# A change to a kernel

A Trainium2 kernel in raw Bass. Each change is traced through the code before it is run; then its result is given, and at the end why.

## The inputs

From the reference program:

~~~python
kernel_name = 'mk_vit_tower_d1_tok_img256_r4_731083'
~~~

The reference program's inputs, by name, type and shape:

~~~text
x: float32 [64, 1, 224, 224]
L0_tok_weight: float32 [1600, 64]
L0_tok_bias: float32 [64]
L0_attn_w_qkv: float32 [192, 64]
L0_attn_b_qkv: float32 [192]
L0_attn_w_proj: float32 [64, 64]
L0_attn_b_proj: float32 [64]
L0_attn_scale: float32 []
L0_attn_riem_scale: float32 []
L0_attn_grassman_scale: float32 []
L0_attn_bn_gamma: float32 [24]
L0_attn_bn_beta: float32 [24]
L0_attn_bn_mean: float32 [24]
L0_attn_bn_var: float32 [24]
L0_attn_conv_w: float32 [8, 24]
L0_attn_conv_b: float32 [8]
L0_ffn_router_w1: float32 [64, 32]
L0_ffn_router_b1: float32 [32]
L0_ffn_router_w2: float32 [32, 6]
L0_ffn_router_b2: float32 [6]
L0_ffn_expert_w1: float32 [6, 64, 64]
L0_ffn_expert_b1: float32 [6, 64]
L0_ffn_expert_w2: float32 [6, 64, 64]
L0_ffn_expert_b2: float32 [6, 64]
L0_ffn_expert_w3: float32 [6, 64, 64]
L0_ffn_expert_b3: float32 [6, 64]
~~~

## The kernel

This version passes the check below. Parts that the changes do not touch are left out, as marked.

~~~python
from contextlib import ExitStack
import concourse.bass as bass
from concourse import mybir
B, IMG = 64, 224
PH, PW, SH, SW = 64, 25, 64, 12
NH = (IMG - PH) // SH + 1
NW = (IMG - PW) // SW + 1
N = NH * NW
C, H = 64, 8
D = C // H
E, RH = 6, 32
EPS = 1e-5
PAIRS = B // 2
COLS = PAIRS * N
GROUPS = 4
GP = PAIRS // GROUPS
GN = GP * N
# ... lines 18 to 20 left out
HI = H * NI
QM = (QB + 1) * NI
XW = SW * (NW - 1) + PW + 1
SP = GP // 2
SN = SP * N
STEPS = 2 * GROUPS
STRIPS = SP * NH
# ... lines 28 to 34 left out
TT = 2 * N
T2 = PAIRS // 2
BP = PAIRS // 2
BT = T2 // 2
EW = 2 * E
# ... lines 40 to 42 left out
def _columns():
    at, where = 0, {}
    for name, n in [("tok", WO * C), ("vec", 32),
                    ("ident", 128), ("eye64", 64), ("center", 128), ("avg", 128), ("headmask", H), ("eye8", D * D),
# ... lines 47 to 57 left out
def vit_tower_kernel(nc, x, wpack, out):
# ... lines 59 to 64 left out
    with ExitStack() as ctx:
        def sb(name, shape, dtype=f32):
            return ctx.enter_context(nc.sbuf_tensor(name, shape, dtype))
        PS = ctx.enter_context(nc.psum_tensor("banks", [128, 8 * 512], f32))
        bank = [PS[:, 512 * i:512 * (i + 1)] for i in range(8)]
# ... lines 70 to 72 left out
        def w(name, rows=128):
            a, b = COL[name]
            return W[0:rows, a:b]
# ... lines 76 to 84 left out
        VBD = sb("vbd", [128, PAIRS * H * 2 * (D + 1)])
# ... lines 86 to 91 left out
        on = [sb(f"heads{u}", [128, 128]) for u in range(2)]
# ... lines 93 to 98 left out
        kbd = KBD[:, :].rearrange("p (a k n) -> p a k n", a=PAIRS, k=2)
        vbd = VBD[:, :].rearrange("p (a h g d) -> p a h g d", a=PAIRS, h=H, g=2)
        def raw(e, half):
            return pixels_sb[0][64 * half:64 * half + 64, (e % RAWS) * XG:(e % RAWS + 1) * XG]
        def phases(e, half):
            a = (2 * (e % ROWS) + half) * RG
            return pixels_sb[1][:, a:a + RG].rearrange("p (u a j) -> p u a j", u=PHASES, a=STRIPS)
        at = [0]
        def part(b, n):
            a = at[0]
            at[0] += n
            assert at[0] <= (RAWS * XG, ROWS * 2 * RG + PAD)[b], at[0]
            return pixels_sb[b][:, a:a + n]
        qk_tok = [part(0, 4 * 128) for _ in range(2)]
        gmask = [part(0, 4 * C) for _ in range(2)]
        cgram = part(0, D * 32)
        atop = part(0, D * 32)
        aug = part(0, 4 * D * 3 * D)
        etmp = part(0, 4 * D * 2 * D)
# ... lines 118 to 123 stand in the diff
        at[0] = 0
        h1 = [part(0, GN) for _ in range(2)]
        h2 = [part(0, 3 * GN) for _ in range(4)]
        outt = [part(0, GN) for _ in range(2)]
        osb = part(0, T2 * 2 * C)
        at[0] = 0
        er = [part(1, 3 * 2 * NC4 * N) for _ in range(2)]
        tb = [part(1, 2 * NC4 * N) for _ in range(2)]
        pts = [part(1, H * QM) for _ in range(2)]
        rmax = [part(1, 8) for _ in range(2)]
        rmaxc = [part(1, 8) for _ in range(2)]
        rsum = [part(1, 16) for _ in range(2)]
        rh = part(1, 2 * GN)
        lg = part(1, 2 * GN)
        whl = part(1, T2 * 2 * EW)
        NR = 2 * E * BT
        rt = [part(1, NR) for _ in range(7)]
        r1 = [part(1, 2 * BT) for _ in range(4)]
        S = {n: ctx.enter_context(nc.semaphore(n)) for n in """
            w_embed w_rest pix0_0 pix1_0 pix0_1 pix1_1 pix0_2 pix1_2 pix0_3 pix1_3 pix0_4 pix1_4 pix0_5 pix1_5 pix0_6 pix1_6 pix0_7 pix1_7 even0 odd0 even1 odd1 raw_pads embed gelu_done prep sqv
            xc_done sq_done cen_mm var_mm std_done rcp_done xn_done
# ... lines 145 to 151 stand in the diff
            erows_done w1h_done w1l_done x_high x_low l1 h1_done l2 h2_done spread scaled third outt_done out_tr tiles_out stored
            """.split()}
        block = ctx.enter_context(nc.Block())
        outf = out[:, :, :].rearrange("b n c -> (b n) c")
        def gcols(g):
            return slice(g * GN, (g + 1) * GN)
        def spread_bank(n, j):
            return bank[(4, 6, 7)[j] if n >= 4 else 4]
        def output_bank(g):
            return bank[0 if g == GROUPS - 1 else 5]
        def x_parts(g, half):
            a = (2 * (g % 2) + half) * GN
            return xhl[:, a:a + GN]
        def slot(buf, g):
            return buf[:, (g % 2) * GN:(g % 2 + 1) * GN]
        def strips_in(queue, e, half):
            if e >= RAWS:
                queue.wait_ge(S[f"even{half}"], e - RAWS + 1)
                queue.wait_ge(S[f"odd{half}"], e - RAWS + 1)
            dst = raw(e, half).rearrange("p (a c) -> p a c", a=STRIPS)
            b0 = half * PAIRS + e * SP
            for i in range(NH):
                src = x[b0:b0 + SP, 0, i * SH:i * SH + PH, 0:XW].rearrange("b r c -> r b c")
                queue.dma_start(dst[:, i:STRIPS:NH, 0:XW], src).then_inc(S[f"pix{half}_{e}"], 16)
# ... lines 176 to 199 left out
        def _(pool):
# ... lines 201 to 219 left out
            pool.memset(bdm, 0.0).then_inc(S["zero_bdm"], 1)
            def keys(b):
                for g in (2 * b, 2 * b + 1):
                    pool.wait_ge(S["k_done"], g + 1)
                pool.wait_ge(S["q_done"], 2 * b + 2)
                pool.wait_ge(S["zero_bdm"], 1)
                if b == 1:
                    pool.wait_ge(S["kbd_k"], 2)
                    pool.wait_ge(S["atop_mm"], 1)
                for k, src in enumerate((q_sb, k_sb)):
                    pool.tensor_copy(atop.rearrange("p (n a k) -> p a n k", n=D, k=2)[:, :, :, k],
                                     src[:, b * 2 * GN:(b + 1) * 2 * GN].rearrange("p (a n) -> p a n", n=N)[:, :, 0:D])\
                        .then_inc(S["atop_cp"], 1)
                pool.wait_ge(S["atop_cp"], 2 * b + 2)
                for g in (2 * b, 2 * b + 1):
                    pool.tensor_copy(kbd[:, g * GP:(g + 1) * GP, 0, :],
                                     k_sb[:, gcols(g)].rearrange("p (a n) -> p a n", n=N)).then_inc(S["kbd_k"], 1)
            def block_queries(s, u, wait):
                if wait:
                    pool.wait_ge(S["dots"], s - 1)
                qv = q_sb[:, ds(s * N, QB * NI)].rearrange("p (c i) -> p c i", i=NI)
                pool.tensor_tensor(qbd[u][:, :].rearrange("p (c h i) -> p c h i", c=QB, h=H),
# ... lines 242 to 247 stand in the diff
            pool.wait_ge(S["w_rest"], 16)
            for s in range(2):
                block_queries(s, s, False)
            for s in range(2, 10):
                block_queries(s, s % 2, True)
            pool.tensor_copy(erows[:, :].rearrange("p (e c) -> p e c", e=EW),
                             w("erow", 2 * EW).unsqueeze(2).to_broadcast([2 * EW, EW, C])).then_inc(S["erows_done"], 1)
            pool.tensor_copy(w1h[:, :], w("w1")).then_inc(S["w1h_done"], 1)
            pool.wait_ge(S["w1h_done"], 1)
            pool.tensor_tensor(w1l[:, :], w("w1"), w1h[:, :].bitcast(f32), ALU.subtract).then_inc(S["w1l_done"], 1)
            pool.wait_ge(S["erows_done"], 1)
# ... lines 259 to 264 stand in the diff
        @block.scalar
        def _(act):
            def squares_ln(g, tag=""):
                act.wait_ge(S[f"xc{tag}_done"], g + 1)
                if g >= 2:
                    act.wait_ge(S[f"var{tag}_mm"], g - 1)
                nc.scalar.activation(slot(sq, g), slot(xc, g), ACT.Square).then_inc(S[f"sq{tag}_done"], 1)
            def std_ln(g, first_bank, tag=""):
                act.wait_ge(S[f"var{tag}_mm"], g + 1)
                if g >= 2:
                    act.wait_ge(S[f"xn{tag}_done"], g - 1)
                nc.scalar.activation(slot(rstd, g), bank[first_bank + g % 2][:, 0:GN], ACT.Sqrt,
                                     bias=vec("eps")).then_inc(S[f"std{tag}_done"], 1)
            def act_copy(dst, src):
                return nc.scalar.activation(dst, src, ACT.Copy)
            def shift(e):
                to_phases(act, act_copy, e, 1, 0)
            def gelu(g):
                act.wait_ge(S["embed"], 2 * g + 2)
                nc.scalar.activation(h_sb[:, gcols(g)], bank[g % 2][:, 0:GN], ACT.Gelu,
# ... lines 285 to 292 left out
            def tokens(t):
# ... lines 294 to 296 left out
                nc.scalar.activation(qk_tok[t % 2][0:N, :], bank[t % 2][0:N, :], ACT.Copy).then_inc(S["qk_tok_done"], 1)
                act.wait_ge(S["v_mm"], t + 1)
                for half in range(2):
                    r = slice(64 * half, 64 * half + N)
                    nc.scalar.activation(vbd[r, 2 * t:2 * t + 2, :, half, 0:D],
                                         bank[2 + t % 2][r, 0:2 * C].rearrange("p (a h d) -> p a h d", a=2, d=D),
                                         ACT.Copy).then_inc(S["v_tok_done"], 1)
# ... lines 304 to 306 left out
            def grass_keys(b):
                for g in (2 * b, 2 * b + 1):
                    act.wait_ge(S["kp_mm"], g + 1)
                    nc.scalar.activation(kbd[:, g * GP:(g + 1) * GP, 1, :],
                                         bank[4 + 2 * b + g % 2][:, 0:GN].rearrange("p (a n) -> p a n", n=N),
                                         ACT.Copy).then_inc(S["kp_done"], 1)
# ... lines 313 to 357 left out
            def squares(s, u, wait):
# ... lines 359 to 364 left out
                nc.scalar.activation(e, src.rearrange("p g (c k n) -> p g c k n", k=2, n=N)[:, :, :, 0, :],
                                     ACT.Copy).then_inc(S["sq3"], 1)
                nc.scalar.activation(r, src, ACT.Square).then_inc(S["sq3"], 1)
            def exponentials(s, u, wait):
# ... lines 369 to 371 left out
                dst = pr[u][:, :].rearrange("p (c g n) -> p (c g) n", g=2, n=64)[:, :, 0:N]
                nc.scalar.activation(dst, tb[u].rearrange("p (a n) -> p a n", n=N),
                                     ACT.Exp).then_inc(S["exp_s"], 1)
            def keys_out(s, u, wait):
# ... lines 376 to 378 left out
                nc.scalar.activation(pts[u][0:64 + N, :].rearrange("p (h x i) -> p x h i", h=H, i=NI)[:, 0:QB],
                                     bank[4][0:64 + N, 0:QB * HI].rearrange("p (x h i) -> p x h i", x=QB, h=H),
                                     ACT.Copy).then_inc(S["pt_s"], 1)
# ... lines 382 to 387 left out
            def step(s, u, steady=False):
                if steady or 3 <= s < PAIRS + 3:
                    keys_out(s - 3, 1 - u, steady or s >= 5)
                if steady or 2 <= s < PAIRS + 2:
                    exponentials(s - 2, u, steady or s >= 4)
                if steady or s >= 5:
                    heads_out(s - 5)
                if steady or s < PAIRS:
                    squares(s, u, steady or s >= 2)
            def x_high(g):
# ... lines 398 to 400 left out
                for half in range(2):
                    r = slice(64 * half, 64 * half + 64)
                    nc.scalar.activation(x_parts(g, half)[r], q_sb[r, gcols(g)], ACT.Copy).then_inc(S["x_high"], 1)
# ... lines 404 to 418 left out
            def weights_out(b):
                for g in (2 * b, 2 * b + 1):
# ... lines 421 to 423 left out
                    nc.scalar.activation(slot(wt, g), bank[6 + g % 2][0:2 * EW, 0:GN],
                                         ACT.Copy).then_inc(S["wt_done"], 1)
            def expert_part(n, j):
                if j < 3:
                    m = 3 * n + j
                    act.wait_ge(S["l1"], m + 1)
                    if m >= 2:
                        act.wait_ge(S["l2"], m - 1)
                    nc.scalar.activation(h1[m % 2], bank[m % 2][:, 0:GN], ACT.Relu,
                                         bias=vec(f"b1_{j}")).then_inc(S["h1_done"], 1)
                if j >= 1:
                    m = 3 * n + j - 1
                    act.wait_ge(S["l2"], m + 1)
                    if n >= 4:
                        act.wait_ge(S["third"], 3 * (n // 2 - 1))
                    nc.scalar.activation(h2[n % 4][:, (j - 1) * GN:j * GN], bank[2 + m % 2][:, 0:GN], ACT.Relu,
                                         bias=vec(f"b2_{j - 1}")).then_inc(S["h2_done"], 1)
            def tiles_out(g):
                act.wait_ge(S["out_tr"], g + 1)
                nc.scalar.activation(osb[0:TT, g * 8 * C:(g + 1) * 8 * C], output_bank(g)[0:TT, 0:8 * C],
                                     ACT.Copy).then_inc(S["tiles_out"], 1)
            for s in range(6):
# ... lines 446 to 454 stand in the diff
                    squares_ln(0, "2")
                    squares_ln(1, "2")
                elif s == 22:
                    std_ln(0, 6, "2")
                    std_ln(1, 6, "2")
                elif s == 26:
                    x_high(0)
                    x_high(1)
                    router_hidden(0)
                elif s == 27:
                    router_logits(0)
                elif s == 28:
                    router_exp(0, 0)
                elif s == 30:
                    router_exp(0, 1)
                elif s == 32:
                    weights_out(0)
                elif s == PAIRS + 2:
                    for j in range(4):
                        expert_part(0, j)
            for n in range(1, 8):
                for j in range(4):
# ... lines 477 to 480 left out
                    elif (n, j) == (1, 3):
                        std_ln(2, 6, "2")
                        std_ln(3, 6, "2")
                    elif (n, j) == (2, 3):
                        x_high(2)
                        router_hidden(1)
                    elif (n, j) == (3, 2):
                        x_high(3)
                    elif (n, j) in ((3, 1), (5, 1)):
                        tiles_out(n // 2 - 1)
                    elif (n, j) == (3, 0):
                        router_logits(1)
                    elif (n, j) == (4, 0):
                        router_exp(1, 0)
                    elif (n, j) == (4, 3):
                        router_exp(1, 1)
                    elif (n, j) == (6, 0):
# ... lines 498 to 501 left out
        def _(dve):
            count = {}
            def link(ins, name):
                count[name] = count.get(name, 0) + 1
                ins.then_inc(S[name], 1)
                dve.wait_ge(S[name], count[name])
# ... lines 508 to 521 left out
            def scale_ln(g, dst, tag=""):
                dve.wait_ge(S[f"rcp{tag}_done"], 2 * (g + 1))
                nc.vector.tensor_tensor(dst[:, gcols(g)], slot(xc, g), slot(rstd, g), ALU.mult).then_inc(S[f"xn{tag}_done"], 1)
            def normalise_ln(g, dst, tag=""):
                reciprocal_ln(g, tag)
                scale_ln(g, dst, tag)
            def gram_blocks(t):
                dve.wait_ge(S["gram_mm"], t + 1)
                gm = gmask[t % 2][:, :].rearrange("p (a h d) -> p a h d", a=4, h=H)
                if t >= 2:
                    dve.wait_ge(S["cgram_done"], t - 1)
                nc.vector.tensor_tensor(gm, bank[6 + t % 2][:, 0:4 * C].rearrange("p (a h d) -> p a h d", a=4, d=D),
                                        w("headmask").unsqueeze(1).unsqueeze(3).to_broadcast([128, 4, H, D]),
                                        ALU.mult).then_inc(S["gmask_done"], 1)
# ... lines 536 to 539 left out
                nc.vector.tensor_reduce(cgram.rearrange("p (d a) -> p a d", d=D)[:, c:c + 4, :],
                                        gm.rearrange("p a h d -> p a d h"), AX, ALU.add).then_inc(S["cgram_done"], 1)
# ... lines 542 to 549 left out
            def qr_load(b):
                if b == 0:
                    dve.wait_ge(S["w_rest"], 16)
                nc.vector.tensor_copy(A[:, :, :, 2 * D:3 * D],
                                      w("eye8").rearrange("p (d c) -> p d c", d=D).unsqueeze(1)
                                      .to_broadcast([128, 4, D, D])).then_inc(S["aug_done"], 1)
# ... lines 556 to 562 left out
            def eliminate(j):
                m = D - 1 - j
                link(nc.vector.reciprocal(rc, A[:, :, j, j]), "elim")
                link(nc.vector.tensor_tensor(lrow[:, :, 0:m], A[:, :, j, j + 1:D],
                                             rc.unsqueeze(2).to_broadcast([128, 4, m]), ALU.mult), "elim")
                tmp = etmp[:, 0:4 * m * 16].rearrange("p (h i c) -> p h i c", h=4, i=m)
                link(nc.vector.tensor_tensor(tmp, lrow[:, :, 0:m].unsqueeze(3).to_broadcast([128, 4, m, 16]),
                                             A[:, :, j:j + 1, j + 1:j + 17].to_broadcast([128, 4, m, 16]), ALU.mult), "elim")
                rows = A[:, :, j + 1:D, j + 1:j + 17]
                link(nc.vector.tensor_tensor(rows, rows, tmp, ALU.subtract), "elim")
            def qr_scale(b):
# ... lines 574 to 577 left out
                link(nc.vector.reciprocal(small[:, 32:64], small[:, 32:64]), "elim")
                rs = small[:, 32:64].rearrange("p (h d) -> p h d", h=4)
                both = A[:, :, :, D:3 * D]
                link(nc.vector.tensor_tensor(both, both, rs.unsqueeze(3).to_broadcast([128, 4, D, 2 * D]), ALU.mult), "elim")
            def signs(j):
                tjj = A[:, :, j, D + j]
                link(nc.vector.tensor_scalar(u_[:, :, j], tjj, 0.0, -2.0, ALU.is_ge, ALU.mult), "lu")
                if j == D - 1:
                    return
                m = D - 1 - j
                link(nc.vector.scalar_tensor_tensor(npv, u_[:, :, j], 1.0, tjj, ALU.add, ALU.subtract), "lu")
                link(nc.vector.reciprocal(nrc, npv), "lu")
                link(nc.vector.tensor_tensor(lc[:, :, 0:m], A[:, :, j, D + j + 1:2 * D],
                                             nrc.unsqueeze(2).to_broadcast([128, 4, m]), ALU.mult), "lu")
                tmp = etmp[:, 0:4 * m * m].rearrange("p (h k i) -> p h k i", h=4, k=m)
                link(nc.vector.tensor_tensor(tmp, A[:, :, j + 1:D, D + j].unsqueeze(3).to_broadcast([128, 4, m, m]),
                                             lc[:, :, 0:m].unsqueeze(2).to_broadcast([128, 4, m, m]), ALU.mult), "lu")
                tr = A[:, :, j + 1:D, D + j + 1:2 * D]
                link(nc.vector.tensor_tensor(tr, tr, tmp, ALU.add), "lu")
            def signed_inverse(b):
                link(nc.vector.tensor_scalar(sg, small[:, 96:128], 1.0, None, ALU.add), "lu")
                if b == 1:
                    dve.wait_ge(S["sel_mm"], 1)
                nc.vector.tensor_tensor(linv.rearrange("p (h j c) -> p h j c", h=4, j=D), A[:, :, :, 2 * D:3 * D],
                                        sg.rearrange("p (h d) -> p h d", h=4).unsqueeze(3).to_broadcast([128, 4, D, D]),
# ... lines 603 to 612 stand in the diff
                    nc.vector.tensor_tensor(prods[:, j * 256:(j + 1) * 256].rearrange("p (h c a) -> p h c a", h=4, c=D),
# ... lines 614 to 620 stand in the diff
                                             prods[:, 0:256].rearrange("p (h c a) -> p h c a", h=4, c=D),
                                             prods[:, 256:512].rearrange("p (h c a) -> p h c a", h=4, c=D),
                                             ALU.add), "mstep")
# ... lines 624 to 631 stand in the diff
                        r = slice(64 * half, 64 * half + 64)
                        dst = bdm[r, g * GP * 128:(g + 1) * GP * 128].rearrange("p (a c) -> p a c", c=128)
                        nc.vector.tensor_tensor(dst[:, :, 64 * half:64 * half + 64].rearrange("p a (h c) -> p a h c", c=D),
                                                z[r, g * GP:(g + 1) * GP, :].unsqueeze(2).to_broadcast([64, GP, H, D]),
                                                w("headmask")[r].unsqueeze(1).unsqueeze(3).to_broadcast([64, GP, H, D]),
                                                ALU.mult).then_inc(S["bd_done"], 1)
            shift(0)
            shift(1)
            shift(2)
            shift(3)
            center(0, 2)
            shift(4)
            normalise_ln(0, n_sb)
            center(1, 2)
            shift(5)
            dve.wait_ge(S["sqv"], 1)
            dve.wait_ge(S["w_rest"], 16)
            link(nc.vector.reciprocal(mixc[0:HI, 3:6], mixc[0:HI, 0:3]), "prep")
            link(nc.vector.tensor_tensor(mixc[0:HI, 6:9], mixc[0:HI, 3:6], vec("gamma_0", HI, 3), ALU.mult), "prep")
            link(nc.vector.tensor_tensor(mixc[0:HI, 9:12], mixc[0:HI, 6:9], vec("scale_0", HI, 3), ALU.mult), "prep")
            link(nc.vector.tensor_tensor(mixc[0:HI, 12:15], mixc[0:HI, 6:9], vec("mean_0", HI, 3), ALU.mult), "prep")
            link(nc.vector.tensor_tensor(mixc[0:HI, 0:3], vec("beta_0", HI, 3), mixc[0:HI, 12:15], ALU.subtract), "prep")
# ... lines 654 to 657 left out
            for k in range(3):
                cw = w("conv", HI)[:, k * HI:(k + 1) * HI]
                for r in range(2):
                    link(nc.vector.tensor_scalar(convw[r * HI:(r + 1) * HI, k * HI:(k + 1) * HI], cw, mixc[0:HI, 9 + k:10 + k],
                                                 None, ALU.mult), "prep")
# ... lines 663 to 683 left out
            dve.wait_ge(S["cvec_mm"], 1)
            link(nc.vector.tensor_tensor(mixc[0:HI, 15:16], bank[4][0:HI, 508:509], vec("conv_b", HI), ALU.add), "cvec")
            link(nc.vector.tensor_copy(mixc[HI:2 * HI, 15:16], mixc[0:HI, 15:16]), "cvec")
            signed_inverse(0)
            gram_blocks(BT + 3)
            q_times_k(0)
            gram_blocks(BT + 4)
            gram_blocks(BT + 5)
            block_m(0)
            gram_blocks(BT + 6)
            gram_blocks(BT + 7)
            cvec = mixc[:, 15:16]
            def row_max(s, u, wait):
# ... lines 697 to 702 left out
                nc.vector.tensor_scalar(rmaxc[u], rmax[u], cvec, None, ALU.add).then_inc(S["rmaxc_s"], 1)
                dve.wait_ge(S["rmaxc_s"], s + 1)
                nc.vector.scalar_tensor_tensor(tb[u].rearrange("p (r a n) -> p r a n", r=2, n=N), a, cvec,
                                               rmaxc[u].rearrange("p (r a) -> p r a", r=2).unsqueeze(3)
                                               .to_broadcast([128, 2, 4, N]),
                                               ALU.add, ALU.subtract).then_inc(S["sub_s"], 1)
            def normalise(s, u, wait):
# ... lines 710 to 712 left out
                o = bank[5][0:64 + N, 0:H * (D + 1)].rearrange("p (h g d) -> p g h d", g=2, d=D + 1)
                rv = rsum[u][0:64 + N, 0:H].rearrange("p (g h) -> p g h", g=2)
                nc.vector.reciprocal(rv, o[:, :, :, D]).then_inc(S["rsum_s"], 1)
                dve.wait_ge(S["rsum_s"], s + 1)
                for k in range(2):
                    r = slice(64 * k, 64 * k + N)
                    nc.vector.tensor_tensor(on[u][r, :].rearrange("p (g k h d) -> p g k h d", g=2, k=2, d=D)[:, :, k],
                                            o[r, :, :, 0:D], rv[r].unsqueeze(3).to_broadcast([N, 2, H // 2, D]),
                                            ALU.mult).then_inc(S["on_s"], 1)
            def step(s, u, steady=False, between=None):
                if between is not None:
                    between()
                if steady or 1 <= s < PAIRS + 1:
                    row_max(s - 1, 1 - u, steady or s >= 3)
                if steady or 3 <= s < PAIRS + 3:
                    normalise(s - 3, 1 - u, steady or s >= 4)
            def x_low(g):
                for half in range(2):
                    r, other = slice(64 * half, 64 * half + 64), slice(64 * (1 - half), 64 * (1 - half) + 64)
# ... lines 732 to 734 left out
            def residual(b):
                for g in (2 * b, 2 * b + 1):
                    dve.wait_ge(S["proj_mm"], g + 1)
                    nc.vector.scalar_tensor_tensor(k_sb[:, gcols(g)], bank[6 + g % 2][:, 0:GN], vec("bproj"),
                                                   h_sb[:, gcols(g)], ALU.add, ALU.add).then_inc(S["h_attn"], 1)
            def v3(a):
                return a[0:TT, :].rearrange("p (t e) -> p t e", e=E)
            def bc(a):
                return a[0:TT, :].unsqueeze(2).to_broadcast([TT, 2 * BT, E])
            def link_r(ins):
                link(ins, "route")
            pv, rank, ge = v3(rt[2]), v3(rt[3]), v3(rt[6])
            def route_logits(b):
# ... lines 748 to 752 left out
                assert count["route"] == b * ROUTE_ALL + ROUTE_LOGITS
            def route_rank(b, part):
                if part == 1:
# ... lines 756 to 759 left out
                link_r(nc.vector.tensor_tensor(v3(rt[2]), v3(rt[1]), bc(r1[1]), ALU.mult))
                rank_shifts(1, 3)
            def rank_shifts(lo, hi):
                for s in range(lo, hi):
                    link_r(nc.vector.tensor_tensor(ge[:, :, s:E], pv[:, :, 0:E - s], pv[:, :, s:E], ALU.is_ge))
                    link_r(nc.vector.tensor_tensor(rank[:, :, s:E], rank[:, :, s:E], ge[:, :, s:E], ALU.add))
                    link_r(nc.vector.scalar_tensor_tensor(rank[:, :, 0:E - s], rank[:, :, 0:E - s], 1.0,
                                                          ge[:, :, s:E], ALU.add, ALU.subtract))
            def route_top(b):
# ... lines 769 to 771 left out
                assert count["route"] == b * ROUTE_ALL + ROUTE_TOP
            def route_weights(b):
                link_r(nc.vector.tensor_scalar(rt[3][0:TT, :], rt[3][0:TT, :], 2.0, None, ALU.is_lt))
                dve.wait_ge(S["route_exp"], 2 * b + 2)
                link_r(nc.vector.tensor_tensor(rt[6][0:TT, :], rt[5][0:TT, :], rt[3][0:TT, :], ALU.mult))
                link_r(nc.vector.reduce_sum(r1[3][0:TT, :], v3(rt[6]), AX))
                link_r(nc.vector.reciprocal(r1[0][0:TT, :], r1[3][0:TT, :]))
                link_r(nc.vector.tensor_tensor(v3(rt[0]), v3(rt[6]), bc(r1[0]), ALU.mult))
                dst = whl[0:TT, b * BT * 2 * EW:(b + 1) * BT * 2 * EW].rearrange("p (t k e) -> p t k e", k=2, e=EW)
# ... lines 781 to 783 left out
                link_r(nc.vector.tensor_scalar(tv, wv, 4097.0, None, ALU.mult))
                link_r(nc.vector.tensor_tensor(dv, tv, wv, ALU.subtract))
                link_r(nc.vector.tensor_tensor(dst[:, :, 0, :], tv, dv, ALU.subtract))
                link_r(nc.vector.tensor_tensor(dst[:, :, 1, :], wv, dst[:, :, 0, :], ALU.subtract))
                assert count["route"] == (b + 1) * ROUTE_ALL
            def scale(n, j):
# ... lines 790 to 792 left out
                nc.vector.tensor_tensor(a, a, spread_bank(n, j)[:, 0:GN], ALU.mult).then_inc(S["scaled"], 1)
            def add_residual(g):
                dve.wait_ge(S["third"], 3 * (g + 1))
                if g >= 2:
                    dve.wait_ge(S["out_tr"], g - 1)
                nc.vector.tensor_tensor(outt[g % 2], output_bank(g)[:, 0:GN], k_sb[:, gcols(g)], ALU.add).then_inc(S["outt_done"], 1)
            def factorise(i):
                if i < D - 1:
                    eliminate(i)
                elif i == D - 1:
                    qr_scale(1)
                elif i < 2 * D:
                    signs(i - D)
                else:
                    signed_inverse(1)
            step(0, 0)
            qr_load(1)
            factorise(0)
            factorise(1)
            at_step = {1: ((), (2,)), 2: ((3,), (4,)), 3: ((5,), (6,)), 4: ((), (7,)), 5: ((8,), ()), 6: ((9,), (10,)), 7: ((11,), (12,)),
                       8: ((13,), (14,)), 9: ((15,), (16,))}
            for s in range(1, 14):
                mid, after = at_step.get(s, ((), ()))
# ... lines 816 to 825 stand in the diff
                   32: lambda: route_weights(0)}
            for s in range(20, PAIRS + 3):
                step(s, s % 2, False, mid.get(s))
                if s == 20:
                    residual(0)
                elif s == 21:
                    center(0, 6, "2")
                    center(1, 6, "2")
                elif s == 22:
                    reciprocal_ln(0, "2", (0,))
                elif s == 23:
                    scale_ln(0, q_sb, "2")
                elif s == 25:
                    scale_ln(1, q_sb, "2")
                elif s == 27:
                    x_low(0)
                    x_low(1)
                elif s == 28:
                    route_logits(0)
# ... lines 845 to 879 left out
        def _(pe):
# ... lines 881 to 918 left out
            def tokens(t):
                if t >= 2:
                    pe.wait_ge(S["qk_tok_done"], t - 1)
                for a in range(2):
                    c = slice((2 * t + a) * N, (2 * t + a + 1) * N)
# ... lines 924 to 928 left out
                for a in range(2):
                    c = slice((2 * t + a) * N, (2 * t + a + 1) * N)
# ... lines 931 to 951 left out
            def tokens_and_grams(b, between={}):
                for t in range(b * BT + 2, (b + 1) * BT):
# ... lines 954 to 960 left out
                    elif t == BT + 3:
                        q_and_k(3)
                gram((b + 1) * BT - 1)
            def to_rows(dst, src):
                for n in range(D):
                    for r0 in range(0, 128, 32):
                        last = nc.tensor.matmul(dst[r0:r0 + 32, n * 32:(n + 1) * 32], src[:, n * 32:(n + 1) * 32],
                                                ident[:, r0:r0 + 32], start=True, stop=True)
                return last
            def qr_operands(b):
                pe.wait_ge(S["atop_cp"], 2 * b + 2)
                pe.wait_ge(S["std_done"], 3 + b)
                if b == 1:
                    pe.wait_ge(S["gmask_done"], T2)
                to_rows(bank[5 + 2 * b], atop).then_inc(S["atop_mm"], 1)
                pe.wait_ge(S["cgram_done"], (b + 1) * BT)
                to_rows(bank[4 + 2 * b], cgram).then_inc(S["g_mm"], 1)
            def select_q_and_k(b):
                pe.wait_ge(S["linv_done"], b + 1)
                pe.wait_ge(S["cvec"], 2)
                li = linv.rearrange("p (h r) -> p h r", h=4)
                for k in range(2):
                    for jh in range(2):
                        last = nc.tensor.matmul(bank[4 + 2 * b][64 * jh:64 * jh + 64, k * 128:(k + 1) * 128], ident[:, k:128:2],
# ... lines 985 to 991 stand in the diff
                                                w("eye64")[:, BP * i:BP * (i + 1)], start=True, stop=True)
                last.then_inc(S["z_mm"], 1)
            def grass_keys(b):
                for g in (2 * b, 2 * b + 1):
                    pe.wait_ge(S["bd_done"], 4 * b + 2 * (g % 2) + 2)
                    if g % 2 == 1:
                        pe.wait_ge(S["bd_done"], 4 * b + 4)
                    for a in range(GP):
                        p = g * GP + a
                        i = (g % 2) * GP + a
                        for half in range(2):
                            last = nc.tensor.matmul(bank[4 + 2 * b + g % 2][64 * half:64 * half + 64, a * N:(a + 1) * N],
                                                    bdm[:, i * 128 + 64 * half:i * 128 + 64 * half + 64],
                                                    k_sb[:, p * N:(p + 1) * N], start=True, stop=True)
                    last.then_inc(S["kp_mm"], 1)
            pe.wait_ge(S["w_embed"], 16)
            for _ in range(4):
                nc.tensor.matmul(bank[7][:, 0:GN], w("tok")[:, 0:128], w("tok")[:, 0:GN], start=True, stop=True)
            embed(0)
# ... lines 1011 to 1048 left out
            last.then_inc(S["cvec_mm"], 1)
            tokens_and_grams(1, {BT + 4: select_q_and_k, BT + 6: m_to_columns, BT + 7: grass_keys})
            pe.wait_ge(S["kp_done"], 2)
# ... lines 1052 to 1057 left out
            def all_dots(s, u, wait):
                pe.wait_ge(S["qbd_ready"], s + 1)
                if wait:
                    pe.wait_ge(S["sq3"], 2 * s)
                for c in range(NC4):
                    for r in range(2):
                        x = block_at(c, r)
                        for g in range(2):
                            rows = slice(64 * g, 64 * g + 64)
# ... lines 1067 to 1094 left out
            def values(s, u, wait):
# ... lines 1096 to 1101 left out
                for j in range(H // 2):
                    for k in range(2):
                        h = k * (H // 2) + j
                        last = nc.tensor.matmul(bank[5][64 * k:64 * k + N, j * V9:(j + 1) * V9],
                                                pts[u][0:64 + N, h * QM:h * QM + N],
                                                VBD[0:64 + N, ds(s * (H * V9) + h * V9, V9)], start=True, stop=True)
# ... lines 1108 to 1114 left out
            def step(s, u, steady=False):
                if steady or s < PAIRS:
                    all_dots(s, u, steady or s >= 1)
                if steady or 1 <= s < PAIRS + 1:
                    mixing(s - 1, 1 - u, steady or s >= 2)
                if steady or 3 <= s < PAIRS + 3:
                    values(s - 3, 1 - u, steady or s >= 4)
                if steady or 2 <= s < PAIRS + 2:
                    transposes(s - 2, u, steady or s >= 3)
                if steady or s >= 4:
                    out_transposes(s - 4, u, steady or s >= 5)
            def project(b):
                pe.wait_ge(S["o_done"], (b + 1) * BP)
# ... lines 1128 to 1184 left out
            def spread(n, j):
# ... lines 1186 to 1191 left out
                elif 3 * n + j > 0:
# ... lines 1193 to 1201 left out
                    nc.tensor.matmul(output_bank(g)[:, 0:GN], w("b3", 2 * EW), slot(wt, g).bitcast(f32), start=True, stop=False)
                pe.wait_ge(S["scaled"], 3 * (2 * g + 1) + j + 1)
                for half in range(2):
                    last = nc.tensor.matmul(output_bank(g)[64 * half:64 * half + 64, 0:GN], w("w3")[:, j * C:(j + 1) * C],
                                            h2[(2 * g + half) % 4][:, j * GN:(j + 1) * GN], start=False, stop=(j == 2))
                last.then_inc(S["third"], 1)
            def output_tiles(g):
                pe.wait_ge(S["outt_done"], g + 1)
                for t in range(4):
                    last = nc.tensor.transpose(output_bank(g)[0:TT, t * 2 * C:(t + 1) * 2 * C], outt[g % 2][:, t * TT:(t + 1) * TT], ident)
                last.then_inc(S["out_tr"], 1)
            step(0, 0)
            qr_operands(1)
            for s in range(1, 6):
                step(s, s % 2)
            steady(step, 6, 10)
            step(10, 0, True)
            select_q_and_k(1)
            step(11, 1, True)
# ... lines 1221 to 1228 stand in the diff
            after = {20: project, 21: center2, 22: variance2, 26: router_hidden, 27: router_logits, 28: router_transposes,
                     32: route_weights}
            for s in range(20, PAIRS + 4):
                step(s, s % 2)
                if s in after:
                    after[s](0)
                elif s == PAIRS + 2:
                    for j in range(4):
                        expert_part(0, j)
                        if j >= 1:
                            spread(0, j - 1)
            project(1)
            between = {(1, 1): center2, (1, 3): variance2, (2, 3): router_hidden, (3, 0): router_logits,
                       (3, 1): router_transposes, (5, 2): route_weights}
            for n in range(1, 8):
                for j in range(4):
                    expert_part(n, j)
                    if n <= 3 and j >= 1:
                        spread(n, j - 1)
                    elif n >= 6 and j >= 1:
# ... lines 1249 to 1251 left out
                    elif n in (3, 5) and j == 0:
# ... lines 1253 to 1265 left out
def _pack(np, f):
# ... lines 1267 to 1289 left out
    for k in range(3):
        for src, n in (("gamma", "gamma"), ("beta", "beta"), ("mean", "mean"), ("var", "var")):
            V[0:HI, VEC[f"{n}_{k}"]] = np.repeat(f[f"L0_attn_bn_{src}"][k * H:(k + 1) * H], NI)
# ... lines 1293 to 1298 left out
    for half in range(2):
        s = slice(64 * half, 64 * half + 64)
        at("center")[s, s] = np.eye(64) - 1.0 / 64
        at("avg")[s, s] = 1.0 / 64
        for h in range(H):
            at("headmask")[64 * half + D * h:64 * half + D * h + D, h] = 1.0
# ... lines 1305 to 1310 left out
        for part in range(2):
            r = EW * part + E * half
# ... lines 1313 to 1323 left out
    for k in range(3):
        for i in range(NI):
            rows = at("conv")[i:HI:NI]
            rows[:, k * HI + i:(k + 1) * HI:NI] = f["L0_attn_conv_w"][:, k * H:(k + 1) * H].T
# ... lines 1328 to 1342 left out
~~~

## The check

Each version is built for the chip and then run in the instruction-level simulator with its race detector on. The run must end, and the outputs must be finite and agree with the reference within bounds. A version can fail by a data race, a semaphore race, a deadlock, NaN or inf, wrong values, a read of memory that it has not written, or a refusal by the build. The simulator fills memory that was never written with NaN and refuses most reads of bytes that still belong to an earlier tile.

## Change 1, to the kernel above

~~~diff
--- before.py
+++ after.py
@@ -118,6 +118,8 @@
         small = part(0, 256)
         linv = part(0, 4 * D * D)
         ik = part(0, 2 * D * D)
+        iqk = part(0, 4 * D * D)
+        zcols = part(0, D * BP)
         prods = part(0, D // 2 * 4 * D * D)
         mmat = part(0, 4 * D * D)
         bdm = part(0, BP * 128)
@@ -145,7 +147,7 @@
             zero_vbd zero_tok zero_bdm pads
             q_mm k_mm q_done k_done kbd_k tok_tr v_mm qk_tok_done v_tok_done
             gram_mm gmask_done cgram_done atop_cp atop_mm g_mm aug_done elim pivots sqrt_done lu linv_done sel_mm
-            mstep z_mm bd_done kp_mm kp_done cvec_mm cvec
+            mstep z_mm ik_cp sel_cp z_cp bd_done kp_mm kp_done cvec_mm cvec
             qbd_ready dots sq3 mix rmax_s rmaxc_s sub_s exp_s tr_s pt_s av_s rsum_s on_s ot_s o_done
             proj_mm h_attn xc2_done sq2_done cen2_mm var2_mm std2_done rcp2_done xn2_done
             rh_mm rh_done lg_mm lg_done lt_mm route route_exp wt_mm wt_done
@@ -242,6 +244,38 @@
                                    qv.unsqueeze(2).to_broadcast([128, QB, H, NI]),
                                    w("headmask").unsqueeze(1).unsqueeze(3).to_broadcast([128, QB, H, NI]),
                                    ALU.mult).then_inc(S["qbd_ready"], 1)
+            def second_products():
+                pool.wait_ge(S["sel_cp"], 1)
+                pool.wait_ge(S["z_mm"], 1)
+                J = D // 2
+                done = J + 2
+                iqv = iqk[:, 0:128].rearrange("p (h j c) -> p h j c", h=4, j=J)
+                ikv = iqk[:, 128:256].rearrange("p (h j c) -> p h j c", h=4, j=J)
+                for j in range(J):
+                    pool.tensor_tensor(prods[:, j * 256:(j + 1) * 256].rearrange("p (h c a) -> p h c a", h=4, c=D),
+                                       iqv[:, :, j, :].unsqueeze(3).to_broadcast([128, 4, D, D]),
+                                       ikv[:, :, j, :].unsqueeze(2).to_broadcast([128, 4, D, D]),
+                                       ALU.mult).then_inc(S["mstep"], 1)
+                pool.wait_ge(S["mstep"], done + J)
+                pool.tensor_tensor(prods[:, 0:512], prods[:, 0:512], prods[:, 512:1024], ALU.add).then_inc(S["mstep"], 1)
+                pool.wait_ge(S["mstep"], done + 1 + J)
+                pool.tensor_tensor(mmat.rearrange("p (c h a) -> p h c a", c=D, h=4),
+                                   prods[:, 0:256].rearrange("p (h c a) -> p h c a", h=4, c=D),
+                                   prods[:, 256:512].rearrange("p (h c a) -> p h c a", h=4, c=D),
+                                   ALU.add).then_inc(S["mstep"], 1)
+            def second_blocks():
+                pool.wait_ge(S["z_cp"], 1)
+                pool.wait_ge(S["kp_mm"], 2)
+                pool.wait_ge(S["qbd_ready"], 15)
+                z = zcols.rearrange("p (c a) -> p a c", c=D)
+                for g in range(2):
+                    for half in range(2):
+                        r = slice(64 * half, 64 * half + 64)
+                        dst = bdm[r, g * GP * 128:(g + 1) * GP * 128].rearrange("p (a c) -> p a c", c=128)
+                        pool.tensor_tensor(dst[:, :, 64 * half:64 * half + 64].rearrange("p a (h c) -> p a h c", c=D),
+                                           z[r, g * GP:(g + 1) * GP, :].unsqueeze(2).to_broadcast([64, GP, H, D]),
+                                           w("headmask")[r].unsqueeze(1).unsqueeze(3).to_broadcast([64, GP, H, D]),
+                                           ALU.mult).then_inc(S["bd_done"], 1)
             keys(0)
             keys(1)
             pool.wait_ge(S["kbd_k"], GROUPS)
@@ -259,6 +293,11 @@
             pool.wait_ge(S["w1l_done"], 1)
             for s in range(10, PAIRS):
                 block_queries(s, s % 2, True)
+                if s == 12:
+                    second_products()
+                elif s == 14:
+                    second_blocks()
+                    pool.wait_ge(S["bd_done"], 8)
         def steady(step, lo, hi):
             for s in range(lo, hi):
                 step(s, s % 2, True)
@@ -446,9 +485,15 @@
                 step(s, s % 2)
                 if s == 4:
                     pivot_roots(1)
-            steady(step, 6, 14)
+            steady(step, 6, 11)
+            act.wait_ge(S["sel_mm"], 2)
+            nc.scalar.activation(iqk, bank[6][:, 0:256], ACT.Copy).then_inc(S["sel_cp"], 1)
+            steady(step, 11, 13)
+            act.wait_ge(S["z_mm"], 2)
+            nc.scalar.activation(zcols, bank[7][:, 0:D * BP], ACT.Copy).then_inc(S["z_cp"], 1)
+            steady(step, 13, 15)
             grass_keys(1)
-            steady(step, 14, 20)
+            steady(step, 15, 20)
             for s in range(20, PAIRS + 5):
                 step(s, s % 2)
                 if s == 21:
@@ -603,10 +648,8 @@
                                         ALU.mult).then_inc(S["linv_done"], 1)
             def q_times_k(b):
                 dve.wait_ge(S["sel_mm"], b + 1)
-                if b == 1:
-                    dve.wait_ge(S["z_mm"], 1)
                 J = D // 2
-                link(nc.vector.tensor_copy(ik, bank[4 + 2 * b][:, 128:256]), "mstep")
+                link(nc.vector.tensor_copy(ik, bank[4 + 2 * b][:, 128:256]), "ik_cp")
                 iqv = bank[4 + 2 * b][:, 0:128].rearrange("p (h j c) -> p h j c", h=4, j=J)
                 ikv = ik.rearrange("p (h j c) -> p h j c", h=4, j=J)
                 for j in range(J):
@@ -614,7 +657,7 @@
                                             iqv[:, :, j, :].unsqueeze(3).to_broadcast([128, 4, D, D]),
                                             ikv[:, :, j, :].unsqueeze(2).to_broadcast([128, 4, D, D]),
                                             ALU.mult).then_inc(S["mstep"], 1)
-                count["mstep"] += J
+                count["mstep"] = J
                 dve.wait_ge(S["mstep"], count["mstep"])
                 link(nc.vector.tensor_tensor(prods[:, 0:512], prods[:, 0:512], prods[:, 512:1024], ALU.add), "mstep")
                 link(nc.vector.tensor_tensor(mmat.rearrange("p (c h a) -> p h c a", c=D, h=4),
@@ -624,8 +667,6 @@
             def block_m(b):
                 dve.wait_ge(S["z_mm"], b + 1)
                 dve.wait_ge(S["zero_bdm"], 1)
-                if b == 1:
-                    dve.wait_ge(S["kp_mm"], 2)
                 z = bank[5 + 2 * b][:, 0:D * BP].rearrange("p (c a) -> p a c", c=D)
                 for g in range(2):
                     for half in range(2):
@@ -816,10 +857,6 @@
                 step(s, s % 2, s >= 6, lambda: [factorise(i) for i in mid])
                 for i in after:
                     factorise(i)
-                if s == 10:
-                    q_times_k(1)
-                elif s == 12:
-                    block_m(1)
             steady(step, 14, 20)
             mid = {23: lambda: reciprocal_ln(0, "2", (1,)), 24: lambda: reciprocal_ln(1, "2", (0,)),
                    25: lambda: reciprocal_ln(1, "2", (1,)), 29: lambda: route_rank(0, 0), 30: lambda: route_rank(0, 1),
@@ -985,7 +1022,7 @@
                                                 li[:, :, jh * 32:(jh + 1) * 32], start=True, stop=True)
                 last.then_inc(S["sel_mm"], 1)
             def m_to_columns(b):
-                pe.wait_ge(S["mstep"], (D // 2 + 3) * (b + 1))
+                pe.wait_ge(S["mstep"], (D // 2 + 2) * (b + 1))
                 for c in range(D):
                     for i in range(4):
                         last = nc.tensor.matmul(bank[5 + 2 * b][32 * i:32 * i + 32, c * BP:(c + 1) * BP], mmat[:, c * 32:(c + 1) * 32],
@@ -1221,8 +1258,8 @@
             step(12, 0, True)
             m_to_columns(1)
             step(13, 1, True)
+            step(14, 0, True)
             grass_keys(1)
-            step(14, 0, True)
             step(15, 1, True)
             pe.wait_ge(S["kp_done"], 4)
             steady(step, 16, 20)
~~~

### Trace

1. The hunks, in order.
   - New SBUF parts in `pixels_sb[0]`: `iqk` and `zcols`. `prods`, `mmat` and `bdm` move up.
   - New semaphores `ik_cp`, `sel_cp`, `z_cp`.
   - Pool gains `second_products` (`mstep`, `prods`, `mmat`) and `second_blocks` (`bdm`, `bd_done`), called after query blocks 12 and 14.
   - The scalar engine copies bank 6 to `iqk` before its step 11 and bank 7 to `zcols` before step 13. Its `grass_keys(1)` comes before step 15.
   - The vector engine: the `ik` copy counts on `ik_cp`, `count["mstep"] = J`, the b == 1 waits go, and `q_times_k(1)` and `block_m(1)` go.
   - PE: `m_to_columns` waits 6(b+1), and `grass_keys(1)` follows step 14.

2. Space and overlays. N = 3·17 = 51, GN = 408, BP = 16. The first layout was 1024+512+256+256+768+512+256+256+128+1024+256+2048 = 7296 elements. Adding 256 and 128 gives 7680. The second layout over the same buffer is 816+4896+816+2048 = 8576 and already meets the assert, so 7680 does too.

3. Does moving `bdm` from 5248..7296 to 5632..7680 put its memset on a raw slot that it did not touch before? XG is not printed, but a slot holds 12 strips of at least 218 columns, so XG ≥ 2616. The new end 7680 is below 3·2616 = 7848, so slot 3 is never reached, and the lower end only rises. The slots touched are a subset of the old ones. The memset's preceding waits are left out; the subset argument covers them.

4. `mstep` on the vector side, b = 0. `link(..., "ik_cp")` waits for 1. Four products reach 4, `count["mstep"] = J` waits 4, and the two links wait 5 and 6. PE `m_to_columns(0)` waits (4+2)·1 = 6, which matches. Pool has `done = 6`: its products reach 10, with waits at 10 and then 11, and the last add makes 12. PE for b = 1 waits 12.

5. Can a Pool increment of `mstep` meet a vector or PE wait early? Pool first waits `sel_cp` 1. That needs `sel_mm` 2, which needs `linv_done` 2, incremented in `signed_inverse(1)` after all six vector waits have passed. Pool also waits `z_mm` 1, posted by PE after its wait for 6. All increments up to 6 precede all Pool ones.

6. `bd_done`. The vector engine makes 4 and Pool makes 5 to 8. Pool waits `kp_mm` 2, and PE posts that after `wait_ge(S["bd_done"], 4)`. PE for g = 2 waits 4+0+2 = 6, and for g = 3 waits 8. Could the wait for 6 pass before both halves of the first group have landed, since halves run on different Q7 cores? The Trainium skill's GPSIMD reference says an instruction completes only when all eight cores report done, with idle cores sending a dummy request, and each core takes its queue in order. So the third block cannot complete before the second, and 6 means both halves of group 0.

7. Pool reads after Pool writes. The skill's warning is that consecutive Pool instructions are no barrier between cores. `prods` is read after the waits at 10 and 11, all on the same partitions. `second_blocks` reads `zcols`, which ACT wrote, after `z_cp`. `bdm` zeros were written by Pool's memset. The vector blocks waited for `zero_bdm`, and Pool itself reaches them through `kp_mm`. The order closes.

8. Legality. Pool operands are `iqk`, `prods`, `mmat`, `zcols`, `bdm` and `headmask`, all SBUF; PSUM is read only by the ACT copies. Each pattern has three free dims, as in `block_queries`. Shapes: `iqk[:, 0:128]` as h=4, j=4, c=8 is 128. `zcols` as c=8, a=16 is 128, and groups take a = 0..7 and 8..15. `iqk` holds q at 0:128 and k at 128:256, the layout that `select_q_and_k` writes with `k * 128`.

9. PSUM lifetime. Bank 6 is filled by `select_q_and_k(1)`, copied by ACT after `sel_mm` 2, and overwritten by `grass_keys(1)` g = 2. That overwrite waits `bd_done` 6, which follows Pool's waits on `sel_cp` and `z_cp`. Bank 7 is filled after `mstep` 12, copied after `z_mm` 2 and overwritten behind `bd_done` 8. The vector reads of old bank 6 and 7 contents in `qr_load(1)` precede `linv_done` 2, on which PE waits before `select_q_and_k(1)`.

10. `prods` and `mmat` reuse. The vector reads of `prods` finished before `mstep` 6, PE's read of `mmat` before `z_mm` 1, and Pool waits on `z_mm` 1. PE's reads of `bdm` in batch 0 finished at `kp_mm` 2. `iqk` and `zcols` are each written once, and `wait_ge(S["sel_cp"], 1)` and `wait_ge(S["z_cp"], 1)` stand before their reads.

11. Deadlock at the first insertion. PE after step 10 runs `select_q_and_k(1)`, needing `linv_done` 2 from factorise(16) at vector step 9. ACT, finished with its step 10, waits `sel_mm` 2 and copies. PE step 11 needs `sq3` 22 (ACT squares(10), already issued) and `pt_s` from ACT step 11, whose input is PE step 10's transposes. No cycle.

12. At the second. Pool block 12 waits `dots` 11, from PE step 10, then runs the products. PE step 12 needs `qbd_ready` 13, posted before them. PE then waits `mstep` 12, which needs `sel_cp` and `z_mm` 1. ACT, after its step 12, waits `z_mm` 2, posted after PE step 12. PE step 12 takes squares(11), keys_out(9) and exponentials(10), all within ACT steps up to 12. It closes.

13. At the third. Pool block 13 waits `dots` 12 and block 14 waits 13, from PE steps 11 and 12. `qbd_ready` 15 is Pool's own count after blocks 0..14. PE steps 13 and 14 need `qbd_ready` 14 and 15, both posted before `second_blocks`. PE then waits `bd_done` 6 and 8. ACT steps 13 and 14 run beforehand, and its `grass_keys(1)` waits `kp_mm` 3 and 4. PE step 15 needs squares(14), from ACT step 14. `kp_done` 4 is awaited before PE step 16, the first to read `kbd` pair 16.

14. Waits removed from the vector queue: `sel_mm` 2, `z_mm` 1 and 2, `kp_mm` 2, `zero_bdm`, and its own waits on `mstep` for b = 1. Do later vector writes lean on them? `residual(0)` overwrites `k_sb` columns after `proj_mm`, which PE posts long after `grass_keys(1)`. `outt` overlaps `bdm`, but `add_residual` waits `third`. ACT's writes of `h2` over `iqk`, `zcols` and `prods` follow its wait for `kp_mm` 4, which follows `bd_done` 8 and all Pool reads.

15. Weighing. No fault was found. The riskiest new access is PE's `grass_keys(1)` reading `bdm` and overwriting banks 6 and 7. It is closed by the `bd_done` waits of 6 and 8 behind Pool's `wait_ge(S["z_cp"], 1)`. The remaining doubt lies in left-out lines. The version is expected to pass.

Verdict before the run: it passes the check (chance of passing: 88 in 100).

### Result

The version passed the check. It also gave the right result on a Trainium2 chip.

## Why change 1 passed

A near version was refused by the build:

~~~text
ValueError: I-205 (InstTensorCopy): ins[0], tensor 'banks', is in PSUM, which the Pool engine (nc.gpsimd) cannot read or write, and the compiler refuses it. Issue this instruction on nc.vector or nc.scalar, or give it a tensor in SBUF
  line 1369, in kernel: vit_tower_kernel(nc, x, wp, out)
  line 199, in vit_tower_kernel: @block.gpsimd
  line 296, in _: second_products()
  line 250, in second_products: pool.tensor_copy(ik, bank[6][:, 128:256]).then_inc(S["mstep"], 1)
~~~

From that version to this one (the hunks that bear on the fault; 6 others are left out):

~~~diff
--- before.py
+++ after.py
@@ -119,4 +119,6 @@
         linv = part(0, 4 * D * D)
         ik = part(0, 2 * D * D)
+        iqk = part(0, 4 * D * D)
+        zcols = part(0, D * BP)
         prods = part(0, D // 2 * 4 * D * D)
         mmat = part(0, 4 * D * D)
@@ -244,12 +246,10 @@
                                    ALU.mult).then_inc(S["qbd_ready"], 1)
             def second_products():
-                pool.wait_ge(S["sel_mm"], 2)
+                pool.wait_ge(S["sel_cp"], 1)
                 pool.wait_ge(S["z_mm"], 1)
                 J = D // 2
-                done = J + 3
-                pool.tensor_copy(ik, bank[6][:, 128:256]).then_inc(S["mstep"], 1)
-                pool.wait_ge(S["mstep"], done + 1)
-                iqv = bank[6][:, 0:128].rearrange("p (h j c) -> p h j c", h=4, j=J)
-                ikv = ik.rearrange("p (h j c) -> p h j c", h=4, j=J)
+                done = J + 2
+                iqv = iqk[:, 0:128].rearrange("p (h j c) -> p h j c", h=4, j=J)
+                ikv = iqk[:, 128:256].rearrange("p (h j c) -> p h j c", h=4, j=J)
                 for j in range(J):
                     pool.tensor_tensor(prods[:, j * 256:(j + 1) * 256].rearrange("p (h c a) -> p h c a", h=4, c=D),
@@ -265,7 +265,8 @@
                                    ALU.add).then_inc(S["mstep"], 1)
             def second_blocks():
-                pool.wait_ge(S["z_mm"], 2)
+                pool.wait_ge(S["z_cp"], 1)
                 pool.wait_ge(S["kp_mm"], 2)
-                z = bank[7][:, 0:D * BP].rearrange("p (c a) -> p a c", c=D)
+                pool.wait_ge(S["qbd_ready"], 15)
+                z = zcols.rearrange("p (c a) -> p a c", c=D)
                 for g in range(2):
                     for half in range(2):
@@ -484,5 +486,11 @@
                 if s == 4:
                     pivot_roots(1)
-            steady(step, 6, 15)
+            steady(step, 6, 11)
+            act.wait_ge(S["sel_mm"], 2)
+            nc.scalar.activation(iqk, bank[6][:, 0:256], ACT.Copy).then_inc(S["sel_cp"], 1)
+            steady(step, 11, 13)
+            act.wait_ge(S["z_mm"], 2)
+            nc.scalar.activation(zcols, bank[7][:, 0:D * BP], ACT.Copy).then_inc(S["z_cp"], 1)
+            steady(step, 13, 15)
             grass_keys(1)
             steady(step, 15, 20)
~~~

The message states the deciding rule: Pool cannot read or write PSUM, and the compiler refuses such an instruction. The Trainium skill's PSUM page says the same.

The near version broke it in `pool.tensor_copy(ik, bank[6][:, 128:256])`, the instruction the message names. Its `iqv` in `bank[6]` and `z` in `bank[7]` were further PSUM operands for Pool. The build stopped at the first, so those were not run.

Here ACT, which may read PSUM, copies `bank[6][:, 0:256]` into `iqk` and `bank[7][:, 0:D * BP]` into `zcols`. Pool's `iqv`, `ikv` and `z` are views of those SBUF parts.

The detour adds two handoffs, and both are ordered. ACT waits `sel_mm` 2 and `z_mm` 2 before its copies, and Pool waits `sel_cp` 1 and `z_cp` 1 before its reads. PE overwrites banks 6 and 7 in `grass_keys(1)` only after `bd_done` 6 and 8. Pool can post those only after both copies have landed.

The copies also stand where ACT does not block its own producers. The one for `sel_mm` 2 follows ACT step 10, and PE issues that work after its step 10. The one for `z_mm` 2 follows ACT step 12, and PE issues that work after its step 12.

The trace in hindsight. The forecast was right. Step 8 decided it, by finding every Pool operand in SBUF; steps 9 and 11 to 13 closed the copies, the bank reuse and the queue order.

Step 5 is false in "after all six vector waits have passed". The vector engine makes six increments of `mstep` but three waits on it, at 4, 5 and 6. The ordering it draws still holds. Step 8 is false in "Each pattern has three free dims": the add on `prods[:, 0:512]` has one free dim, which does no harm. Step 6's premise that the halves run on different Q7 cores is false too: the cores are counted from the start partition of the operand, so both 64-partition halves use the same cores. Its conclusion about the count of 6 still holds.

Step 3's "The slots touched are a subset of the old ones" is unproven. `XG` is left out, and with 2·XG between 7296 and 7680 the moved range would newly reach slot 2. The pass settles this for the simulator's run. Steps 9 and 13 lean on left-out lines for `qr_load(1)` and for parts of PE and ACT steps.

To carry over. When work on PSUM results moves to Pool, check that every operand, views included, is in SBUF. Then check that the engine copying it out waits for the matmul, that Pool waits for the copy, and that the bank's next writer waits behind the copy.
